# A change to a kernel

A Trainium2 kernel in raw Bass. Each change is traced through the code before it is run; then its result is given, and at the end why.

## The inputs

From the reference program:

~~~python
kernel_name = 'mk_perceiver_d1_seqx_r4_138c11'
~~~

The reference program's inputs, by name, type and shape:

~~~text
x: float32 [32, 64, 256]
ctx_1024: float32 [32, 1601, 256]
L0_xattn_Wq: float32 [256, 256]
L0_xattn_bq: float32 [256]
L0_xattn_Wk: float32 [256, 256]
L0_xattn_bk: float32 [256]
L0_xattn_Wv: float32 [256, 256]
L0_xattn_bv: float32 [256]
L0_xattn_Wp: float32 [256, 256]
L0_xattn_bp: float32 [256]
L0_attn_attn_circuit_params: float32 [16, 16]
L0_attn_ffn_circuit_params: float32 [16]
L0_attn_w1: float32 [1024, 16]
L0_attn_b1: float32 [1024]
L0_attn_w2: float32 [256, 1024]
L0_attn_b2: float32 [256]
L0_attn_gamma1: float32 [256]
L0_attn_beta1: float32 [256]
L0_attn_gamma2: float32 [256]
L0_attn_beta2: float32 [256]
L0_ffn_sg: float32 [704, 256]
L0_ffn_su: float32 [704, 256]
L0_ffn_sd: float32 [256, 704]
L0_ffn_rg: float32 [7, 704, 256]
L0_ffn_ru: float32 [7, 704, 256]
L0_ffn_rd: float32 [7, 256, 704]
L0_ffn_wr: float32 [7, 256]
L0_ffn_rb: float32 [7]
~~~

## The kernel

This version passes the check below. Parts that the changes do not touch are left out, as marked.

~~~python
import numpy as np
from contextlib import ExitStack
import concourse.bass as bass
from concourse import mybir
F32 = mybir.dt.float32
F32R = mybir.dt.float32r
ALU = mybir.AluOpType
ACT = mybir.ActivationFunctionType
AX = mybir.AxisListType
P = 128
B, SQ, D = 32, 64, 256
SK = 1601
H, HD = 16, 16
NC = D // P
PAIRS = H // 2
QK = 4
KQ = 402
SKP = QK * KQ
KLAST = SK - (QK - 1) * KQ
KT = -(-SK // P)
KTL = SK - (KT - 1) * P
TG = -(-KT // 4)
NT = B * SQ // P
KSTEPS = NC * QK
VSTEPS = -(-KT // 2)
STEPS = KSTEPS + VSTEPS
K_ORDER = [("k", i // QK, i % QK) for i in range(KSTEPS)]
V_ORDER = [("v", 2 * i) for i in range(VSTEPS)]
STEP_ORDER = [K_ORDER[0]] + [s for i in range(VSTEPS) for s in (V_ORDER[i], K_ORDER[i + 1])]
SLOT_STEPS = ((0,), (1, 2), (3, 4), (5, 6, 7), (8,), (9, 10), (11, 12), (13, 14))
HALF = PAIRS // NC
STACK = 3 * 32
PIECES = 2
COPIES = 16 * 3 * HALF
SCALE = float(HD) ** 0.5
EPS = 1e-5
FF = 1024
FC = FF // P
E, EI = 7, 704
EC = -(-EI // P)
NEXP = E + 1
TOK = B * SQ
GT = 4
NG = NT // GT
BR = 256
BJ = BR // P
TOPK = 2
NBLK = (TOPK * TOK + E * (BR - 1)) // BR
HEAD = TOK // BR // 2
NALL = NBLK + 2 * HEAD
ZROWS = NBLK * BR // NG
COMBINED_IN = {NALL - 3: range(0, 4), NALL - 2: range(4, 9), NALL - 1: range(9, NT)}
TWO_PI_PARTS = (6.28125, 2.0 * np.pi - 6.28125)
ROUND = 12582912.0
def rows_keys(t):
    return P if t < KT - 1 else KTL
def project_queries(nc, x, wq, bq, ident, q_scr):
    with ExitStack() as ctx:
        sb = lambda n, s, d=F32: ctx.enter_context(nc.sbuf_tensor(n, s, d))
        sem = lambda n: ctx.enter_context(nc.semaphore(n))
        x_sb = sb("q_x", [P, NT, D])
        wq_sb = sb("q_wq", [P, NC, D])
        bq_sb, bq_scaled = sb("q_bq", [P, NC]), sb("q_bqs", [P, NC])
        id_sb = sb("q_id", [P, P])
        stats = sb("q_stats", [P, NT, 6])
        mv = sb("q_mv", [P, NT, 2])
        vare, expo, rstd = sb("q_vare", [P, NT]), sb("q_expo", [P, NT]), sb("q_rstd", [P, NT])
        xT = sb("q_xT", [P, NC, TOK])
        qT = sb("q_qT", [P, 4, 512])
        q_hi = sb("q_hi", [P, NC, TOK], F32R)
        q_lo = sb("q_lo", [P, NC, TOK], F32R)
        ps_t = ctx.enter_context(nc.psum_tensor("q_pst", [P, 4, 512], F32))
        ps_q = ctx.enter_context(nc.psum_tensor("q_psq", [P, 4, 512], F32))
        x_loaded = [sem(f"q_xl{g}") for g in range(NG)]
        w_loaded, stored, bias_ready = sem("q_w_loaded"), sem("q_stored"), sem("q_br")
        stat_done, aggr_done, var_done, pow_set, pow_done, norm_done = (
            sem("q_stat"), sem("q_aggr"), sem("q_var"), sem("q_pset"), sem("q_pow"), sem("q_norm"))
        t_filled, t_copied, q_filled, q_biased, q_hi_done, q_split = (
            sem("q_tf"), sem("q_tc"), sem("q_qf"), sem("q_qb"), sem("q_qh"), sem("q_qs"))
        block = ctx.enter_context(nc.Block())
        cols = lambda g: slice(g * 512, (g + 1) * 512)
        @block.sync
        def _(sp):
            for g in range(NG):
                sp.dma_start(x_sb[:, GT * g:GT * (g + 1), :], x[GT * g:GT * (g + 1)].rearrange("t p d -> p t d")).then_inc(x_loaded[g], 16)
                if g == 0:
                    for dst, src in ((id_sb, ident), (wq_sb, wq), (bq_sb, bq)):
                        sp.dma_start(dst[:], src).then_inc(w_loaded, 16)
            for g in range(NG):
                sp.wait_ge(q_split, NC * (g + 1))
                for i, part in enumerate((q_hi, q_lo)):
                    sp.dma_start(q_scr[i].rearrange("(m p) t -> p m t", p=P)[:, :, cols(g)], part[:, :, cols(g)].bitcast(F32)).then_inc(stored, 16)
            sp.wait_ge(stored, 32 * NG)
        @block.gpsimd
        def _(pool):
            nc.gpsimd.memset(expo[:], -0.5).then_inc(pow_set, 1)
            pool.wait_ge(pow_set, 1)
            for g in range(NG):
                tiles = slice(GT * g, GT * (g + 1))
# ... lines 100 to 102 left out
        def _(dve):
            def sums(g):
# ... lines 105 to 111 left out
                tiles = slice(GT * g, GT * (g + 1))
# ... lines 113 to 118 left out
            def lower(g):
                for m in range(NC):
                    i = NC * g + m
                    dve.wait_ge(q_hi_done, i + 1)
                    nc.vector.tensor_tensor(q_lo[:, m, cols(g)], qT[:, i % 4, :], q_hi[:, m, cols(g)].bitcast(F32), ALU.subtract).then_inc(q_split, 1)
# ... lines 124 to 134 left out
        def _(act):
            act.wait_ge(bias_ready, 1)
            def copy_rows(g):
                for k in range(NC):
                    i = NC * g + k
                    act.wait_ge(t_filled, i + 1)
                    nc.scalar.copy(xT[:, k, cols(g)], ps_t[:, i % 4, :]).then_inc(t_copied, 1)
            copy_rows(0)
            for g in range(NG):
                if g < NG - 1:
                    copy_rows(g + 1)
                for m in range(NC):
                    i = NC * g + m
                    act.wait_ge(q_filled, i + 1)
                    if i >= 4:
                        act.wait_ge(q_split, i - 3)
                    nc.scalar.activation(qT[:, i % 4, :], ps_q[:, i % 4, :], ACT.Identity, bias=bq_scaled[:, m:m + 1], scale=SCALE).then_inc(q_biased, 1)
                    act.wait_ge(q_biased, i + 1)
                    nc.scalar.copy(q_hi[:, m, cols(g)], qT[:, i % 4, :]).then_inc(q_hi_done, 1)
        @block.tensor
        def _(pe):
            pe.wait_ge(w_loaded, 48)
            def turn(g):
                pe.wait_ge(norm_done, GT * (g + 1))
                for k in range(NC):
                    i = g * NC + k
                    if i >= 4:
                        pe.wait_ge(t_copied, i - 3)
                    for j in range(GT):
                        mm = nc.tensor.transpose(ps_t[:, i % 4, j * P:(j + 1) * P],
                                                 x_sb[:, GT * g + j, k * P:(k + 1) * P], id_sb[:])
                    mm.then_inc(t_filled, 1)
            turn(0)
            for g in range(NG):
                if g < NG - 1:
                    turn(g + 1)
                pe.wait_ge(t_copied, NC * (g + 1))
                for m in range(NC):
                    i = g * NC + m
                    if i >= 4:
                        pe.wait_ge(q_biased, i - 3)
                    for k in range(NC):
                        mm = nc.tensor.matmul(ps_q[:, i % 4, :], wq_sb[:, k, m * P:(m + 1) * P],
                                              xT[:, k, cols(g)], start=(k == 0), stop=(k == NC - 1))
                    mm.then_inc(q_filled, 1)
def cross_attention(nc, ctxT, x, q_scr, wk, bk, wv, bv, wp, rows, ident, x1_scr, x1_mv):
    with ExitStack() as ctx:
        sb = lambda n, s, d=F32: ctx.enter_context(nc.sbuf_tensor(n, s, d))
        ps = lambda n, s: ctx.enter_context(nc.psum_tensor(n, s, F32))
        sem = lambda n: ctx.enter_context(nc.semaphore(n))
        raw = sb("a_raw", [P, SKP])
        c_hi, c_lo = sb("a_chi", [P, 2, NC, SKP], F32R), sb("a_clo", [P, 2, NC, SKP], F32R)
        k_hi, k_lo = sb("a_khi", [P, SKP], F32R), sb("a_klo", [P, SKP], F32R)
        k_st = sb("a_kst", [STACK, PAIRS, SKP], F32R)
        v_sb = sb("a_v", [P, 2, KT, D])
        probs = sb("a_probs", [P, 2, SKP])
        pT = sb("a_pT", [P, HALF, KT, P])
        first_ctx = pT[:].rearrange("p j t q -> p (j t q)")[:, 0:2 * NC * SKP].rearrange("p (s k c) -> p s k c", s=2, k=NC)
        w_raw = probs[:, 0, 0:2 * NC * D].rearrange("p (w k d) -> p w k d", w=2, k=NC)
        w_hi, w_lo = sb("a_whi", [P, 2, NC, D], F32R), sb("a_wlo", [P, 2, NC, D], F32R)
        bk_sb, bv_sb = sb("a_bk", [P, NC]), sb("a_bv", [P, NC])
        wp_sb = sb("a_wp", [P, NC, D])
        bp_sb = sb("a_bp", [P, D])
        id_sb = sb("a_id", [P, P])
        bd = sb("a_bd", [STACK, 2, PAIRS, P], F32R)
        own = sb("a_own", [P, 2])
        tick = sb("a_tick", [P, 1])
        nmax = sb("a_nmax", [P, 2, PAIRS])
        esum, rinv = sb("a_esum", [P, 2, PAIRS]), sb("a_rinv", [P, HALF])
        scale = sb("a_sc", [P, HALF, 2, HD])
        scale_T, o_first = sb("a_sT", [P, 2 * SQ]), sb("a_os", [P, SQ])
        oT = sb("a_oT", [P, NC, P])
        x_t = sb("a_x", [P, D])
        x_stats = sb("a_xst", [P, 6])
        ps_s, ps_t, ps_o, ps_k = ps("a_pss", [P, QK, 512]), ps("a_pst", [P, 2, 512]), ps("a_pso", [P, 512]), ps("a_psk", [P, 512])
        w_loaded, w_hi_done, ctx0_hi_done, ctx0_split = sem("a_wl"), sem("a_wh"), sem("a_c0"), sem("a_c0s")
        const_loaded, first_loaded, ctx_loaded, q_loaded, x_loaded = sem("a_cl"), sem("a_fl"), sem("a_ctxl"), sem("a_ql"), sem("a_xl")
        stacked = [[sem(f"a_st{m}{z}") for z in range(PIECES)] for m in range(NC)]
        w_split, ctx_hi_done, ctx_split, bd_zeroed, ticked = sem("a_ws"), sem("a_ch"), sem("a_cs"), sem("a_bz"), sem("a_tk")
        kv_filled, k_hi_done, kv_copied = sem("a_kvf"), sem("a_khd"), sem("a_kvc")
        s_filled, max_ready, probs_ready = sem("a_sf"), sem("a_mr"), sem("a_pr")
        t_filled, t_copied_act, t_copied_dve = sem("a_tf"), sem("a_tca"), sem("a_tcd")
        own_set, sum_inverse, scale_ready, scale_turned, scale_copied = sem("a_ow"), sem("a_sui"), sem("a_sr"), sem("a_stu"), sem("a_sco")
        o_filled, o_scaled_done, o_normed = sem("a_of"), sem("a_od"), sem("a_on")
        y_filled, x1_biased, x1_ready, x1_summed, x1_free = sem("a_yf"), sem("a_xb"), sem("a_x1r"), sem("a_x1s"), sem("a_x1f")
        block = ctx.enter_context(nc.Block())
        first_banks = [ps_k[:]] + [ps_s[:, i, :] for i in range(QK)]
        bank_of = lambda s: ps_o if s % 2 else ps_k
        CONSTS = 5
        @block.sync
        def _(sp):
            def fill_queries(n, slot):
                for i, part in enumerate((0, 0, 1)):
                    for e in range(2):
                        r = 32 * i + HD * e
                        src = q_scr[part, :, bass.ds(n * SQ, SQ)].rearrange("(p e d) t -> e d p t", e=2, d=HD)[e]
                        sp.dma_start(bd[r:r + HD, slot, :, SQ * e:SQ * (e + 1)].bitcast(F32), src).then_inc(q_loaded, 16)
            def stack_keys(n, m, z):
                sp.wait_ge(kv_copied, STEPS * n + STEP_ORDER.index(("k", m, QK // PIECES * (z + 1) - 1)) + 1)
                cols = slice(z * SKP // PIECES, (z + 1) * SKP // PIECES)
                for j in range(HALF):
                    if z == 0 and j > 1 and not (isinstance(n, int) and n == 0):
                        sp.wait_ge(s_filled, PAIRS * (n - 1) + HALF * m + j + 1)
                    for i, part in enumerate((k_hi, k_lo, k_hi)):
                        sp.dma_start(k_st[32 * i:32 * i + 32, HALF * m + j, cols].bitcast(F32),
                                     part[32 * j:32 * j + 32, cols].bitcast(F32)).then_inc(stacked[m][z], 16)
            def load_ctx(n, k):
                sp.dma_start(raw[:], ctxT[bass.ds(n, 1), :, k, :].rearrange("a p s -> p (a s)")).then_inc(ctx_loaded, 16)
            sp.dma_start(w_raw[:, 0], wk).then_inc(w_loaded, 16)
            sp.dma_start(w_raw[:, 1], wv).then_inc(w_loaded, 16)
            sp.dma_start(first_ctx[:, 0], ctxT[0]).then_inc(first_loaded, 16)
            for dst, src in ((bk_sb[:], bk), (bv_sb[:], bv), (wp_sb[:], wp), (bp_sb[:], rows[:, 0]), (id_sb[:], ident)):
                sp.dma_start(dst, src).then_inc(const_loaded, 16)
            sp.wait_ge(bd_zeroed, 1)
            fill_queries(0, 0)
            sp.wait_ge(first_loaded, 16)
            sp.dma_start(first_ctx[:, 1], ctxT[1]).then_inc(first_loaded, 16)
            for m, z in ((0, 0), (0, 1), (1, 0)):
                stack_keys(0, m, z)
            def body(it, first, last):
                for b in range(2):
                    n = 2 * it + b
                    ahead = not (last and b == 1)
                    stack_keys(n, 1, 1)
                    if ahead:
                        if not (first and b == 0):
                            sp.wait_ge(s_filled, PAIRS * n)
                        fill_queries(n + 1, 1 - b)
                    if not last:
                        if not (first and b == 0):
                            sp.wait_ge(ctx_split, NC * (n + 1))
                        load_ctx(n + 2, 0)
                    if b == 0 and not first:
                        sp.wait_ge(x1_free, 16 * it - 15)
                        sp.dma_start(x_t[:], x[bass.ds(it - 1, 1)].rearrange("a p d -> (a p) d")).then_inc(x_loaded, 16)
                    if ahead:
                        stack_keys(n + 1, 0, 0)
                    if not last:
                        sp.wait_ge(ctx_split, NC * (n + 1) + 1)
                        load_ctx(n + 2, 1)
                    if ahead:
                        stack_keys(n + 1, 0, 1)
                    if b == 0 and not first:
                        sp.wait_ge(x1_summed, 2 * it)
                        sp.dma_start(x1_scr[bass.ds(it - 1, 1)].rearrange("a p d -> (a p) d"), x_t[:]).then_inc(x1_free, 16)
                    if ahead:
                        stack_keys(n + 1, 1, 0)
            for it in range(NT):
                body(it, it == 0, it == NT - 1)
            sp.wait_ge(x1_free, 16 * (NT - 1) + 1)
            sp.dma_start(x_t[:], x[NT - 1]).then_inc(x_loaded, 16)
            sp.wait_ge(x1_summed, 2 * NT)
            sp.dma_start(x1_scr[NT - 1], x_t[:]).then_inc(x1_free, 16)
            sp.wait_ge(x1_free, 16 * NT + 1)
        @block.gpsimd
        def _(pool):
            def split_ctx(n, s, k, src):
                nc.gpsimd.tensor_tensor(out=tick[:], in0=tick[:], in1=tick[:], op=ALU.mult).then_inc(ticked, 1)
                nc.gpsimd.tensor_copy(c_hi[:, s, k], src).then_inc(ctx_hi_done, 1)
                pool.wait_ge(ctx_hi_done, NC * (n - 1) + k + 1)
                for q in range(QK):
                    cols = slice(q * KQ, (q + 1) * KQ)
                    last = nc.gpsimd.tensor_tensor(out=c_lo[:, s, k, cols], in0=src[:, cols], in1=c_hi[:, s, k, cols].bitcast(F32), op=ALU.subtract)
                last.then_inc(ctx_split, 1)
            nc.gpsimd.memset(bd[:].bitcast(F32), 0.0).then_inc(bd_zeroed, 1)
            nc.gpsimd.memset(tick[:], 0.0).then_inc(ticked, 1)
            pool.wait_ge(ticked, 1)
            pool.wait_ge(first_loaded, 32)
            for k in range(NC):
                split_ctx(1, 1, k, first_ctx[:, 1, k])
            def body(it):
                for b in range(2):
                    n = 2 * it + b
                    pool.wait_ge(kv_filled, STEPS * (n + 1))
                    for k in range(NC):
                        pool.wait_ge(ctx_loaded, 16 * (NC * n + k + 1))
                        split_ctx(n + 2, b, k, raw[:])
            for it in range(NT - 1):
                body(it)
        @block.scalar
        def _(act):
            def copy_tiles(g, p, i):
                act.wait_ge(t_filled, TG * g + i + 1)
                nc.scalar.copy(pT[:, p % HALF, 4 * i:4 * i + 4, :], ps_t[:, i % 2, :].rearrange("p (t q) -> p t q", q=P)).then_inc(t_copied_act, 1)
            def exponentials(g, b, p):
                act.wait_ge(max_ready, g + 1)
                pr = probs[:, p % 2, 0:SK]
                nc.scalar.activation(pr, pr, ACT.Exp, bias=nmax[:, b, p:p + 1], scale=-1.0,
                                     accum_out=esum[:, b, p:p + 1]).then_inc(probs_ready, 1)
            act.wait_ge(w_loaded, 32)
            nc.scalar.copy(w_hi[:], w_raw).then_inc(w_hi_done, 1)
            act.wait_ge(first_loaded, 16)
            for k in range(NC):
                nc.scalar.copy(c_hi[:, 0, k, :], first_ctx[:, 0, k, :]).then_inc(ctx0_hi_done, 1)
            def body(it, first):
                for b in range(2):
                    n = 2 * it + b
                    for p in range(PAIRS):
                        g = PAIRS * n + p
                        prev = not first or b > 0 or p > 0
                        if prev:
                            copy_tiles(g - 1, (p - 1) % PAIRS, 0)
                            copy_tiles(g - 1, (p - 1) % PAIRS, 1)
                            if p % HALF == 0:
                                copy_tiles(g - 1, (p - 1) % PAIRS, 2)
                        exponentials(g, b, p)
                        if prev and p % HALF > 0:
                            copy_tiles(g - 1, (p - 1) % PAIRS, 2)
            for it in range(NT):
                body(it, it == 0)
            g = PAIRS * B - 1
            for i in range(3):
                copy_tiles(g, PAIRS - 1, i)
        @block.vector
        def _(dve):
            def take_scores(g, b, p, behind):
                dve.wait_ge(s_filled, g + 1)
                if behind:
                    dve.wait_ge(t_filled, TG * (g - 1))
                nc.vector.tensor_scalar(probs[:, p % 2, :].rearrange("p (b k) -> p b k", b=QK), ps_s[:, :, 0:KQ], -1.0, None,
                                        ALU.mult, ALU.min, accum_out=nmax[:, b, p:p + 1]).then_inc(max_ready, 1)
            def copy_step(n, slot, s, bank):
                dve.wait_ge(kv_filled, STEPS * n + s + 1)
                kind, *at = STEP_ORDER[s]
                if kind == "k":
                    m, q = at
                    if q % (QK // PIECES) == 0:
                        z = q // (QK // PIECES)
                        if m == 1:
                            dve.wait_ge(stacked[0][z], COPIES * (n + 1))
                        elif not (isinstance(n, int) and n == 0):
                            dve.wait_ge(stacked[1][z], COPIES * n)
                    hi, lo = (t[:, q * KQ:(q + 1) * KQ] for t in (k_hi, k_lo))
                    nc.vector.tensor_scalar(hi, bank[:, 0:KQ], bk_sb[:, m:m + 1], None, ALU.add).then_inc(k_hi_done, 1)
                    dve.wait_ge(k_hi_done, KSTEPS * n + QK * m + q + 1)
                    nc.vector.scalar_tensor_tensor(out=lo, in0=bank[:, 0:KQ], scalar=bk_sb[:, m:m + 1], in1=hi.bitcast(F32),
                                                   op0=ALU.add, op1=ALU.subtract).then_inc(kv_copied, 1)
                else:
                    t = at[0]
                    if t < KT - 1:
                        nc.vector.tensor_copy(v_sb[:, slot, t:t + 2, :], bank[:, :].rearrange("p (t d) -> p t d", t=2)).then_inc(kv_copied, 1)
                    else:
                        nc.vector.tensor_copy(v_sb[0:KTL, slot, t, :], bank[0:KTL, 0:D]).then_inc(kv_copied, 1)
            def copy_tail(g, p):
                dve.wait_ge(t_filled, TG * (g + 1))
                nc.vector.tensor_copy(pT[0:KTL, p % HALF, KT - 1, :], ps_t[0:KTL, (TG - 1) % 2, 0:P]).then_inc(t_copied_dve, 1)
            def copy_scale(w):
                dve.wait_ge(scale_turned, w + 1)
                nc.vector.tensor_copy(scale_T[:], ps_t[:, (TG - 1) % 2, P:2 * P]).then_inc(scale_copied, 1)
            def spread_scale(w, pairs, b, h):
                dve.wait_ge(probs_ready, pairs)
                nc.vector.reciprocal(rinv[:], esum[:, b, HALF * h:HALF * (h + 1)]).then_inc(sum_inverse, 1)
                dve.wait_ge(sum_inverse, w + 1)
                nc.vector.tensor_tensor(scale[:], rinv[:].unsqueeze(2).unsqueeze(3).to_broadcast([P, HALF, 2, HD]),
                                        own[:].unsqueeze(1).unsqueeze(3).to_broadcast([P, HALF, 2, HD]), ALU.mult).then_inc(scale_ready, 1)
            def normalise(w, b, h):
                dve.wait_ge(scale_copied, w + 1)
                dve.wait_ge(o_filled, w + 1)
                nc.vector.tensor_tensor(o_first[:], ps_o[:, 0:SQ], scale_T[:, 0:SQ], ALU.mult).then_inc(o_scaled_done, 1)
                nc.vector.tensor_tensor(ps_o[:, P:P + SQ], ps_o[:, SQ:P], scale_T[:, SQ:P], ALU.mult).then_inc(o_scaled_done, 1)
                dve.wait_ge(o_scaled_done, 2 * w + 2)
                nc.vector.scalar_tensor_tensor(out=oT[:, h, SQ * b:SQ * (b + 1)], in0=ps_o[:, P:P + SQ], scalar=bv_sb[:, h:h + 1],
                                               in1=o_first[:], op0=ALU.add, op1=ALU.add).then_inc(o_normed, 1)
            def residual(t):
                dve.wait_ge(x_loaded, 16 * (t + 1))
                nc.vector.tensor_tensor(x_t[:], x_t[:], bp_sb[:], ALU.add).then_inc(x1_biased, 1)
                dve.wait_ge(x1_biased, t + 1)
                dve.wait_ge(y_filled, t + 1)
                nc.vector.tensor_tensor(x_t[:], ps_t[:, 1, D:2 * D], x_t[:], ALU.add).then_inc(x1_ready, 1)
                dve.wait_ge(x1_ready, t + 1)
                nc.vector.bn_stats(out=x_stats[:], in_=x_t[:]).then_inc(x1_summed, 1)
                dve.wait_ge(x1_summed, 2 * t + 1)
                nc.vector.bn_aggr(out=x1_mv[:, t, :], in_=x_stats[:]).then_inc(x1_summed, 1)
            nc.vector.memset(own[:], 0.0).then_inc(own_set, 1)
            dve.wait_ge(own_set, 1)
            nc.vector.memset(own[0:SQ, 0:1], 1.0).then_inc(own_set, 1)
            nc.vector.memset(own[SQ:P, 1:2], 1.0).then_inc(own_set, 1)
            nc.vector.memset(x_t[:], 0.0).then_inc(x1_free, 1)
            dve.wait_ge(own_set, 3)
            dve.wait_ge(w_hi_done, 1)
            nc.vector.tensor_tensor(w_lo[:], w_raw, w_hi[:].bitcast(F32), ALU.subtract).then_inc(w_split, 1)
            for k in range(NC):
                dve.wait_ge(ctx0_hi_done, k + 1)
                nc.vector.tensor_tensor(c_lo[:, 0, k, :], first_ctx[:, 0, k, :], c_hi[:, 0, k, :].bitcast(F32), ALU.subtract).then_inc(ctx0_split, 1)
            dve.wait_ge(const_loaded, 16 * CONSTS)
            for s in range(STEPS):
                copy_step(0, 0, s, first_banks[s % (QK + 1)])
            def body(it, first, last):
                for b in range(2):
                    n = 2 * it + b
                    ahead = not (last and b == 1)
                    for p in range(PAIRS):
                        g = PAIRS * n + p
                        prev = not first or b > 0 or p > 0
                        h, of = (1, 1 - b) if p == 0 else (0, b)
                        w = 2 * n - 1 if p == 0 else 2 * n
                        if p % HALF == 0 and prev:
                            spread_scale(w, g, of, h)
                        take_scores(g, b, p, not first or b > 0 or p > 1)
                        if p % HALF == 0:
                            if ahead:
                                copy_step(n + 1, 1 - b, SLOT_STEPS[p][0], ps_k)
                            if prev:
                                copy_scale(w)
                                copy_tail(g - 1, (p - 1) % PAIRS)
                                if b == 0 and p == HALF and not first:
                                    residual(it - 1)
                                normalise(w, of, h)
                        else:
                            steps = SLOT_STEPS[p] if ahead else ()
                            for s in steps[0:1]:
                                copy_step(n + 1, 1 - b, s, bank_of(s))
                            copy_tail(g - 1, (p - 1) % PAIRS)
# ... lines 448 to 451 left out
            spread_scale(2 * B - 1, PAIRS * B, 1, 1)
            copy_scale(2 * B - 1)
            copy_tail(PAIRS * B - 1, PAIRS - 1)
# ... lines 455 to 457 left out
        def _(pe):
# ... lines 459 to 477 left out
            def step_ahead(n, slot, s, it, first):
# ... lines 479 to 481 left out
                elif s == SLOT_STEPS[HALF + 1][0]:
# ... lines 483 to 487 left out
                    mm = nc.tensor.matmul(ps_s[:, q, 0:KQ], bd[:, b, p, :], k_st[:, p, q * KQ:(q + 1) * KQ], start=True, stop=True)
                mm.then_inc(s_filled, 1)
            def turn(g, p, i, behind):
                if i >= 2:
                    pe.wait_ge(t_copied_act, 3 * g + i - 1)
                elif behind:
                    pe.wait_ge(t_copied_act if i == 0 else t_copied_dve, 3 * g if i == 0 else g)
                for t in range(4 * i, min(4 * i + 4, KT)):
                    r = rows_keys(t)
                    mm = nc.tensor.transpose(ps_t[0:r, i % 2, (t % 4) * P:(t % 4 + 1) * P],
                                             probs[:, p % 2, t * P:t * P + r], id_sb[:])
                mm.then_inc(t_filled, 1)
            def turn_scale(w):
                pe.wait_ge(scale_ready, w + 1)
                nc.tensor.transpose(ps_t[:, (TG - 1) % 2, P:2 * P], scale[:].rearrange("p j e d -> p (j e d)"), id_sb[:]).then_inc(scale_turned, 1)
            def weigh(g, b, h):
                pe.wait_ge(t_copied_act, 3 * g - 1)
                for t in range(KT):
                    if t == 8:
                        pe.wait_ge(t_copied_act, 3 * g)
                    if t == KT - 1:
                        pe.wait_ge(t_copied_dve, g)
                    r = rows_keys(t)
                    for j in range(HALF):
                        p = HALF * h + j
                        mm = nc.tensor.matmul(ps_o[32 * j:32 * j + 32, 0:P], v_sb[0:r, b, t, 32 * p:32 * p + 32], pT[0:r, j, t, :],
                                              start=(t == 0), stop=(t == KT - 1))
                mm.then_inc(o_filled, 1)
            def project_out(t):
                pe.wait_ge(o_normed, 4 * t + 4)
                for e in range(NC):
                    mm = nc.tensor.matmul(ps_t[:, 1, D:2 * D], oT[:, e, :], wp_sb[:, e, :], start=(e == 0), stop=(e == NC - 1))
                mm.then_inc(y_filled, 1)
            pe.wait_ge(const_loaded, 16 * CONSTS)
            pe.wait_ge(w_split, 1)
            pe.wait_ge(ctx0_split, NC)
            for s in range(STEPS):
                if s > QK:
                    pe.wait_ge(kv_copied, s - QK)
                step(0, 0, s, first_banks[s % (QK + 1)])
            pe.wait_ge(kv_copied, STEPS)
            def body(it, first, last):
                for b in range(2):
                    n = 2 * it + b
                    ahead = not (last and b == 1)
                    pe.wait_ge(q_loaded, 96 * (n + 1))
                    for p in range(PAIRS):
                        g = PAIRS * n + p
                        prev = not first or b > 0 or p > 0
                        many = not first or b > 0 or p > 1
                        if p % HALF == 0:
                            for piece in stacked[p // HALF]:
                                pe.wait_ge(piece, COPIES * (n + 1))
                            if prev:
                                pe.wait_ge(max_ready, g)
                            scores(b, p)
                            if prev:
                                pe.wait_ge(probs_ready, g)
                                turn(g - 1, (p - 1) % PAIRS, 0, many)
                                turn(g - 1, (p - 1) % PAIRS, 1, many)
                            if ahead:
                                if p == 0:
                                    pe.wait_ge(ctx_split, NC * (n + 1))
                                step_ahead(n + 1, 1 - b, SLOT_STEPS[p][0], it, first)
                            if prev:
                                turn(g - 1, (p - 1) % PAIRS, 2, many)
                                turn(g - 1, (p - 1) % PAIRS, 3, many)
                                h, of = (1, 1 - b) if p == 0 else (0, b)
                                w = 2 * n - 1 if p == 0 else 2 * n
                                if b == 0 and p == HALF and not first:
                                    project_out(it - 1)
                                turn_scale(w)
                                if ahead and p == HALF:
                                    pe.wait_ge(kv_copied, STEPS * (n + 1) + SLOT_STEPS[HALF - 1][-1] + 1)
                                elif p == 0:
                                    pe.wait_ge(kv_copied, STEPS * (n + 1) - 1)
                                else:
                                    pe.wait_ge(o_normed, w)
                                weigh(g, of, h)
                        else:
                            steps = SLOT_STEPS[p] if ahead else ()
                            pe.wait_ge(max_ready, g)
                            scores(b, p)
                            pe.wait_ge(probs_ready, g)
                            turn(g - 1, p - 1, 0, many)
                            if b == 0 and p == HALF + 1 and not first:
                                pe.wait_ge(x1_ready, it)
                            turn(g - 1, p - 1, 1, many)
                            if steps:
                                step_ahead(n + 1, 1 - b, steps[0], it, first)
                            turn(g - 1, p - 1, 2, many)
                            turn(g - 1, p - 1, 3, many)
                            for s in steps[1:]:
                                step_ahead(n + 1, 1 - b, s, it, first)
            for it in range(NT):
                body(it, it == 0, it == NT - 1)
            g = PAIRS * B - 1
            pe.wait_ge(probs_ready, g + 1)
            for i in range(TG):
                turn(g, PAIRS - 1, i, True)
            turn_scale(2 * B - 1)
            pe.wait_ge(o_normed, 2 * B - 1)
            weigh(g + 1, 1, 1)
            project_out(NT - 1)
class Chain:
    def __init__(self, eng, sem):
        self.eng, self.sem, self.n = eng, sem, 0
    def __call__(self, ins):
        self.n += 1
        ins.then_inc(self.sem, 1)
        return self.n
    def wait(self, n=None):
        self.eng.wait_ge(self.sem, self.n if n is None else n)
def circuit_ffn(nc, x1_scr, x1_mv, rows, w1, b1, w2, wr, rb, ident, x2_scr, rows_scr, top_scr, wgt_scr):
    with ExitStack() as ctx:
        sb = lambda n, s, d=F32: ctx.enter_context(nc.sbuf_tensor(n, s, d))
        ps = lambda n, s: ctx.enter_context(nc.psum_tensor(n, s, F32))
        sem = lambda n: ctx.enter_context(nc.semaphore(n))
        x1, u, a, t, c, heads = (sb(f"f_{n}", [P, NT, D]) for n in ("x1", "u", "a", "t", "c", "hd"))
        row, ffn_row = sb("f_rows", [P, 6, D]), sb("f_frow", [P, D])
        q_row = sb("f_qrow", [P, 2, HD])
        stats, mv, vare, expo, rstd = sb("f_st", [P, NT, 6]), sb("f_mv", [P, NT, 2]), sb("f_va", [P, NT]), sb("f_ex", [P, NT]), sb("f_rs", [P, NT])
        scale, shift = sb("f_scl", [P, NT]), sb("f_sft", [P, NT])
        half_pi = sb("f_hp", [P, 1])
        qx, qn, qc, q_heads, qs = (sb(f"f_{n}", [P, NT, HD]) for n in ("qx", "qn", "qc", "qhd", "qs"))
        qt = sb("f_qt", [P, NT, 3, HD], F32R)
        w1_raw, w1_sb = sb("f_w1r", [3 * HD, FF]), sb("f_w1", [3 * HD, FF], F32R)
        b1_sb, w2_sb = sb("f_b1", [P, FC]), sb("f_w2", [P, FC, D])
        wr_sb, rb_sb, id_sb = sb("f_wr", [P, NC, E]), sb("f_rb", [P, E]), sb("f_id", [P, P])
        qT, hT = sb("f_qT", [3 * HD, TOK], F32R), sb("f_hT", [P, 2, FC, 512])
        xT = sb("f_xT", [P, NT // 2, 2 * NC, P])
        lg, pr, rank, cmp, tiny = sb("f_lg", [P, NT, E]), sb("f_pr", [P, NT, E]), sb("f_rk", [P, NT, E]), sb("f_cmp", [P, NT, E]), sb("f_ty", [P, NT])
        top, wgt = sb("f_top", [P, TOPK, NT, E]), sb("f_wgt", [P, TOPK, NT])
        ps_q, ps_h, ps_f, ps_x, ps_l = ps("f_psq", [3 * HD, 512]), ps("f_psh", [P, 2, 512]), ps("f_psf", [P, 2, 512]), ps("f_psx", [P, 2, 512]), ps("f_psl", [P, 512])
        zero = sb("f_zero", [P, D])
        zeroed, loaded, expo_set, consts_set, stored, dv = sem("f_ze"), sem("f_ld"), sem("f_es"), sem("f_cs"), sem("f_st"), sem("f_dv")
        GROUPS = ((0, 2), (2, 2), (4, 4), (8, 4), (12, 2), (14, 2))
        UNITS = NT // 2
        units_to = lambda g: (GROUPS[g][0] + GROUPS[g][1]) // 2
        group_of = [g for g, (_, n) in enumerate(GROUPS) for _ in range(n // 2)]
        x1_loaded = [sem(f"f_xl{g}") for g in range(len(GROUPS))]
        var_done, rstd_done, scale_set, centred = ([sem(f"f_{n}{i}") for i in range(4)] for n in ("vd", "rd", "ss", "ce"))
        rounded, reduced, heads_zeroed, absolute, cosines = sem("f_ro"), sem("f_re"), sem("f_hz"), sem("f_ab"), sem("f_co")
        w1_split, q_angle, q_cosines, q_ready = sem("f_w1s"), sem("f_qa"), sem("f_qc"), sem("f_qr")
        qt_filled, qt_copied, h_filled, h_copied, f_filled, f_added = sem("f_qf"), sem("f_qtc"), sem("f_hf"), sem("f_hc"), sem("f_ff"), sem("f_fa")
        x2_ready = sem("f_x2")
        xt_filled, xt_copied, l_filled, exp_in, exp_done, plan_ready = sem("f_xf"), sem("f_xc"), sem("f_lf"), sem("f_ei"), sem("f_ed"), sem("f_mr")
        block = ctx.enter_context(nc.Block())
        G1, B1, FB, G2, B2 = 1, 2, 3, 4, 5
        order = lambda text: [(s, int(i)) for s, i in (z.split(".") for z in text.split())]
        DVE_ORDER = order(
            "round.0 reduce.0 rows.0 round.1 reduce.1 round.2 reduce.2 residual.0 residual.1 scale1.0 round.3 q_angles.0 affine.0 circuit.0 residual.2 scale1.1 "
            "reduce.3 scale1.2 q_angles.1 round.4 q_angles.2 circuit.1 circuit.2 residual.3 add.0 sums.0 scale1.3 round.5 reduce.4 reduce.5 q_angles.3 affine.1 "
            "affine.2 circuit.3 residual.4 residual.5 add.1 scale1.4 scale2.0 scale1.5 sums.1 add.2 second.0 scale2.1 q_angles.4 q_angles.5 second.1 add.3 "
            "circuit.4 circuit.5 sums.2 affine.3 affine.4 affine.5 scale3.0 scale2.2 scale3.1 add.4 second.2 scale3.2 add.5 sums.3 scale2.3 second.3 add.6 sums.4 "
# ... lines 643 to 659 left out
        tiles = lambda g: slice(GROUPS[g][0], sum(GROUPS[g]))
        each = lambda g: range(GROUPS[g][0], sum(GROUPS[g]))
        unit = lambda i: slice(2 * i, 2 * i + 2)
# ... lines 663 to 701 left out
        def _(dve):
# ... lines 703 to 726 left out
            v(nc.vector.tensor_scalar(scale[:], rstd[:], 1.0 / (2.0 * np.pi), None, ALU.mult))
            nc.vector.scalar_tensor_tensor(out=shift[:], in0=x1_mv[:, :, 0], scalar=-1.0, in1=scale[:], op0=ALU.mult, op1=ALU.mult).then_inc(scale_set[0], 1)
# ... lines 729 to 790 left out
            v(nc.vector.tensor_reduce(tiny[:], pr[:], AX.X, ALU.add))
            v(nc.vector.reciprocal(tiny[:], tiny[:]))
            v(nc.vector.tensor_tensor(pr[:], pr[:], bt(tiny[:]), ALU.mult))
            for e in range(E):
                if e < E - 1:
                    ch(nc.vector.tensor_tensor(cmp[:, :, e + 1:], pr[:, :, e + 1:], bt(pr[:, :, e], E - 1 - e), ALU.is_gt))
                if e > 0:
                    ch(nc.vector.tensor_tensor(cmp[:, :, 0:e], pr[:, :, 0:e], bt(pr[:, :, e], e), ALU.is_ge))
# ... lines 799 to 803 left out
            for k in range(TOPK):
                v(nc.vector.tensor_tensor(cmp[:], pr[:], top[:, k], ALU.mult))
                v(nc.vector.tensor_reduce(wgt[:, k], cmp[:], AX.X, ALU.add))
            v(nc.vector.tensor_tensor(tiny[:], wgt[:, 0], wgt[:, 1], ALU.add))
            v(nc.vector.reciprocal(tiny[:], tiny[:]))
            nc.vector.tensor_tensor(wgt[:], wgt[:], tiny[:].unsqueeze(1).to_broadcast([P, TOPK, NT]), ALU.mult).then_inc(plan_ready, 1)
        @block.scalar
        def _(act):
            def centre(g, n, out, src, by):
                act.wait_ge(scale_set[n], g + 1 if n else 1)
                for i in each(g):
                    last = nc.scalar.activation(out[:, i, :], src[:, i, :], ACT.Identity, bias=shift[:, i:i + 1], scale=by[:, i:i + 1])
                last.then_inc(centred[n], 1)
            act.wait_ge(consts_set, 1)
            for stage, g in ACT_ORDER:
                f = lambda z: flat(z, g)
                if stage == "angle":
                    act.wait_ge(x1_loaded[g], 16)
                    centre(g, 0, u, x1, scale)
                elif stage == "cos":
# ... lines 824 to 827 left out
                    nc.scalar.activation(by_head(heads, g)[:, :, 0], by_head(t, g)[:, :, 0], ACT.Sin, bias=half_pi[:, 0:1], scale=-2.0 * np.pi)
                    nc.scalar.activation(by_head(c, g)[:, :, 1:HD], by_head(t, g)[:, :, 1:HD], ACT.Sin, bias=half_pi[:, 0:1],
                                         scale=-2.0 * np.pi).then_inc(cosines, 1)
                elif stage == "centre1":
                    centre(g, 1, a, t, rstd)
                elif stage == "q_cos":
                    act.wait_ge(q_angle, g + 1)
                    nc.scalar.activation(q_heads[:, tiles(g), 0], qn[:, tiles(g), 0], ACT.Sin, bias=half_pi[:, 0:1], scale=-2.0 * np.pi)
                    nc.scalar.activation(qc[:, tiles(g), 1:HD], qn[:, tiles(g), 1:HD], ACT.Sin, bias=half_pi[:, 0:1],
                                         scale=-2.0 * np.pi).then_inc(q_cosines, 1)
# ... lines 838 to 841 left out
                elif stage == "relu":
# ... lines 843 to 847 left out
                    nc.scalar.activation(hT[:, g % 2, j, 0:n * P], ps_h[:, i % 2, 0:n * P], ACT.Relu, bias=b1_sb[:, j:j + 1]).then_inc(h_copied, 1)
# ... lines 849 to 856 left out
            nc.scalar.activation(pr[:], lg[:], ACT.Exp).then_inc(exp_done, 1)
# ... lines 858 to 906 left out
def experts(nc, x2_scr, rows_scr, top_scr, wgt_scr, ys_scr, wgu, wd, ident, tri, blocks, out):
    with ExitStack() as ctx:
        sb = lambda n, s, d=F32: ctx.enter_context(nc.sbuf_tensor(n, s, d))
        ps = lambda n, s: ctx.enter_context(nc.psum_tensor(n, s, F32))
        sem = lambda n: ctx.enter_context(nc.semaphore(n))
# ... lines 912 to 943 left out
        HALVES = (slice(0, 3 * 2 * P), slice(3 * 2 * P, 2 * EI))
# ... lines 945 to 1039 left out
        def _(dve):
# ... lines 1041 to 1048 left out
            def split_gu(w, s, z):
                dve.wait_ge(gu_hi_done, 2 * w + z + 1)
                cols = HALVES[z]
                nc.vector.tensor_tensor(gu_lo[:, s, :, cols], gu_raw[:, s, :, cols], gu_hi[:, s, :, cols].bitcast(F32),
# ... lines 1053 to 1064 left out
            def split_h(b, s, c):
                i = EC * b + c
                dve.wait_ge(h_hi_done, i + 1)
                r = slice(0, P if c < EC - 1 else REST)
# ... lines 1069 to 1160 left out
        def _(act):
# ... lines 1162 to 1164 left out
            def split_gu(w, s, z, nth):
                if z == 0:
                    act.wait_ge(gu_loaded[s], 16 * nth)
                cols = HALVES[z]
                nc.scalar.copy(gu_hi[:, s, :, cols], gu_raw[:, s, :, cols]).then_inc(gu_hi_done, 1)
            def gate(b, s, c):
# ... lines 1171 to 1174 left out
                r = slice(0, P if c < EC - 1 else REST)
                nc.scalar.activation(silu[r, c % 2, :], ps_gu[r, (EC * s + c) % 4, 0:BR], ACT.Silu).then_inc(silu_done, 1)
            def split_h(b, s, c):
# ... lines 1178 to 1181 left out
                r = slice(0, P if c < EC - 1 else REST)
# ... lines 1183 to 1224 left out
        def _(pe):
# ... lines 1226 to 1237 left out
            def gate_up(b, s, c):
# ... lines 1239 to 1242 left out
                for half in range(2 if c < EC - 1 else 1):
                    cols = slice((2 * c + half) * P, (2 * c + half + 1) * P)
                    for k in range(NC):
                        mm = three(bank[:, half * BR:(half + 1) * BR], [z[:, w, k, cols] for z in (gu_hi, gu_lo)],
# ... lines 1247 to 1252 left out
            def down(b, s):
# ... lines 1254 to 1262 left out
                for j in range(BJ):
                    for c in range(EC):
                        if j == 0 and c == EC - 1:
                            pe.wait_ge(h_split, EC * (b + 1))
                        r = slice(0, P if c < EC - 1 else REST)
# ... lines 1268 to 1311 left out
def kernel(**inputs):
# ... lines 1313 to 1318 left out
    ctx = np.concatenate([ctx, np.repeat(ctx[:, -1:], SKP - SK, axis=1)], axis=1)
    pad = EC * P - EI
    def gate_up(g, u):
        cut = EI - EI % P
# ... lines 1323 to 1353 left out
~~~

## The check

Each version is built for the chip and then run in the instruction-level simulator with its race detector on. The run must end, and the outputs must be finite and agree with the reference within bounds. A version can fail by a data race, a semaphore race, a deadlock, NaN or inf, wrong values, a read of memory that it has not written, or a refusal by the build. The simulator fills memory that was never written with NaN and refuses most reads of bytes that still belong to an earlier tile.

## Change 1, to the kernel above

~~~diff
--- before.py
+++ after.py
@@ -30,7 +30,7 @@
 SLOT_STEPS = ((0,), (1, 2), (3, 4), (5, 6, 7), (8,), (9, 10), (11, 12), (13, 14))
 HALF = PAIRS // NC
 STACK = 3 * 32
-PIECES = 2
+PIECES = 1
 COPIES = 16 * 3 * HALF
 SCALE = float(HD) ** 0.5
 EPS = 1e-5
@@ -249,13 +249,12 @@
             fill_queries(0, 0)
             sp.wait_ge(first_loaded, 16)
             sp.dma_start(first_ctx[:, 1], ctxT[1]).then_inc(first_loaded, 16)
-            for m, z in ((0, 0), (0, 1), (1, 0)):
-                stack_keys(0, m, z)
+            stack_keys(0, 0, 0)
             def body(it, first, last):
                 for b in range(2):
                     n = 2 * it + b
                     ahead = not (last and b == 1)
-                    stack_keys(n, 1, 1)
+                    stack_keys(n, 1, 0)
                     if ahead:
                         if not (first and b == 0):
                             sp.wait_ge(s_filled, PAIRS * n)
@@ -267,18 +266,14 @@
                     if b == 0 and not first:
                         sp.wait_ge(x1_free, 16 * it - 15)
                         sp.dma_start(x_t[:], x[bass.ds(it - 1, 1)].rearrange("a p d -> (a p) d")).then_inc(x_loaded, 16)
-                    if ahead:
-                        stack_keys(n + 1, 0, 0)
                     if not last:
                         sp.wait_ge(ctx_split, NC * (n + 1) + 1)
                         load_ctx(n + 2, 1)
-                    if ahead:
-                        stack_keys(n + 1, 0, 1)
                     if b == 0 and not first:
                         sp.wait_ge(x1_summed, 2 * it)
                         sp.dma_start(x1_scr[bass.ds(it - 1, 1)].rearrange("a p d -> (a p) d"), x_t[:]).then_inc(x1_free, 16)
                     if ahead:
-                        stack_keys(n + 1, 1, 0)
+                        stack_keys(n + 1, 0, 0)
             for it in range(NT):
                 body(it, it == 0, it == NT - 1)
             sp.wait_ge(x1_free, 16 * (NT - 1) + 1)
~~~

### Trace

1. The hunks, in order.
 - `PIECES = 1`: each `stacked[m]` holds one semaphore, and `cols` in `stack_keys` becomes all `SKP` = 1608 columns of `k_hi`, `k_lo` and `k_st`. The `kv_copied` target moves to the last k step of m. The test in `copy_step` becomes `q % 4 == 0`.
 - Prologue: three `stack_keys` calls become `stack_keys(0, 0, 0)`.
 - Head of the SP body: `stack_keys(n, 1, 1)` becomes `stack_keys(n, 1, 0)`.
 - Tail of the SP body: the two calls for (n+1, 0) between the x load and the x1 store go. One `stack_keys(n + 1, 0, 0)` takes the place of `stack_keys(n + 1, 1, 0)`, after the x1 store.

2. Constants. KT = 13, VSTEPS = 7, KSTEPS = 8, STEPS = 15. `STEP_ORDER` has k(0,0..3) at 0, 2, 4, 6 and k(1,0..3) at 8, 10, 12, 14. `COPIES` = 16·3·4 = 192, and one full `stack_keys` issues 4·3 DMAs of 16, which is 192. The counts agree.

3. Is `k_st` overwritten while scores still read it? `z == 0 and j > 1` now covers the whole row for j = 2, 3, with `s_filled >= 8(n-1) + 4m + j + 1`. For j = 0, 1 the wait on `kv_copied` must serve. For m = 0 the target is 15n + 7. Step 6 is copied in slot p = 3, after `take_scores` waited on `s_filled` for pairs 0 to 3. For m = 1 the target is 15n + 15, whose copy is in slot 7. The old reads are finished in both cases.

4. Are `k_hi` and `k_lo` rewritten while DMAs still read them? In `copy_step`, q = 0 with m = 1 waits `stacked[0][0] >= 192(n+1)`, and m = 0 waits `stacked[1][0] >= 192n`. Each DMA reads all columns and the wait stands ahead of the first write, so the full count covers every engine's share. Closed.

5. Prologue run. DVE step 8 of batch 0 waits `stacked[0][0] >= 192`. SP reaches `stack_keys(0, 0, 0)` after `bd_zeroed` and `first_loaded`, and needs `kv_copied >= 7`, which steps 0 to 6 give. Then `stack_keys(0, 1, 0)` needs 15. This start makes progress.

6. it = 0, b = 0 (n = 0). SP loads ctx 2; its second load needs `ctx_split >= 3`, which Pool supplies after `kv_filled >= 15`. The x1 block is skipped (`first`). `stack_keys(1, 0, 0)` needs `kv_copied >= 22`, reached in slot 3, and DVE slot 4 waits `stacked[0][0] >= 384`, which follows. For b = 1 (n = 1), `stack_keys(1, 1, 0)` needs 30, `ctx_split >= 4` and 5 come from Pool, and `stack_keys(2, 0, 0)` needs 37. Nothing blocks.

7. it = 1, b = 0 (n = 2), the first trip with the x1 block. After `stack_keys(2, 1, 0)`, the query fill and the first ctx load (`ctx_split >= 6`), the x load passes on `x1_free >= 1` from the memset, and the second ctx load follows at `ctx_split >= 7`. SP then meets `sp.wait_ge(x1_summed, 2 * it)`, a target of 2, ahead of `stack_keys(n + 1, 0, 0)`. Who raises `x1_summed` to 2? Only `residual(0)`, which DVE calls at `b == 0 and p == HALF and not first`, that is n = 2, p = 4.

8. DVE at n = 2, p = 4 runs `take_scores`, then `copy_step(n + 1, 1 - b, SLOT_STEPS[p][0], ps_k)` with s = 8, k(1,0) of batch 3, and only afterwards `residual(it - 1)`. That copy waits `stacked[0][0] >= 192·4 = 768`. Batches 0 to 2 give 576; the last 192 come from `stack_keys(3, 0, 0)`, which SP issues only after `x1_summed >= 2`. DVE waits on SP and SP waits on DVE. Before the change both m = 0 calls stood ahead of the `x1_summed` wait, so no such loop existed.

9. Can another engine break the cycle? Increments of `stacked[0][0]` come only from SP, and those of `x1_summed` only from `residual`. Both waits sit in their engine's own program order, so no schedule slips past. Later trips with b = 0 have the same shape and are not reached.

10. Weighing. Steps 3 to 6 leave the memory ordering sound in the batches that run. The loop in steps 7 and 8 is certain at the third batch. The forecast is a hang, SP and DVE waiting on each other.

Verdict before the run: it deadlocks (chance of passing: 2 in 100).

### Result

The version deadlocked.

~~~text
DeadlockException: Deadlock detected!
simulate(): machine quiescent with 47 timeline(s) still parked — deadlock:
  core 0 I-1770: parked on SemWait { wait: SyncWait { sync_type: semaphore, id: 135, ant_name: Some("a_kvf"), wait_mode: sem_ge_imm, wait_value: Some(60), wait_reg: None }, receive_overhead_ns: 8 }
  core 0 I-2398: parked on SemWait { wait: SyncWait { sync_type: semaphore, id: 141, ant_name: Some("a_tf"), wait_mode: sem_ge_imm, wait_value: Some(81), wait_reg: None }, receive_overhead_ns: 8 }
[cut]
~~~

## Trying a fix

Steps 7 and 8 found it. Both printed waits are downstream: `a_kvf` 60 is Pool's for n = 3, and `a_tf` 81 is ACT's `copy_tiles` for g = 20, the pair n = 2, p = 4. The full-row stack must precede the `x1_summed` wait.

~~~diff
--- before.py
+++ after.py
@@ -270,9 +270,9 @@
                         sp.wait_ge(ctx_split, NC * (n + 1) + 1)
                         load_ctx(n + 2, 1)
+                    if ahead:
+                        stack_keys(n + 1, 0, 0)
                     if b == 0 and not first:
                         sp.wait_ge(x1_summed, 2 * it)
                         sp.dma_start(x1_scr[bass.ds(it - 1, 1)].rearrange("a p d -> (a p) d"), x_t[:]).then_inc(x1_free, 16)
-                    if ahead:
-                        stack_keys(n + 1, 0, 0)
             for it in range(NT):
                 body(it, it == 0, it == NT - 1)
~~~

The stack no longer stands behind `x1_summed`; its own waits are `kv_copied` 15(n+1)+7 and `s_filled` up to 8n+4, both reached by slot 3, so slot 4's copy can run and `residual` follows. The m = 1 stack stays at the next body's head, where slot 7 supplies 15(n+2). Each row still gives 192 counts. The remaining risk is a race that the hang hid, since later batches have not run; the waits on `stacked` and `s_filled` appear to cover it. Chance of passing: 91 in 100.

The patched version passed the check.

The run confirms that all batches end without a deadlock or a reported race; the patched version was not run on a chip. The patch cures the fault and keeps `PIECES = 1`. It gives up one part of the change: the stack's place after the x1 store. The forecast's "both reached by slot 3" rests on left-out lines for the copy of step 6.

## Why change 1 failed

The rule comes from the code: SP and DVE each run their own stream in program order, so SP must not wait for an increment that DVE issues only behind a wait whose own increment SP issues later in its stream. Before the change, both m = 0 pieces for batch n + 1 were issued ahead of the `x1_summed` wait.

A chip would hang too (not run): the Trainium skill's DMA page says a DMA's semaphore wait happens on the issuing sequencer before dispatch.

The trace in hindsight. The forecast was right, and by the real cause. Steps 7 and 8 decided it, and they hold. Recounted, the targets 7, 15, 22, 30, 37, 384 and 768 all hold. Step 3's "Step 6 is copied in slot p = 3" rests on left-out lines for the second and third steps of a slot; the printed `SLOT_STEPS` supports it and the verdict does not need it. The failing run settles that batches 0 and 1 run through, since ACT was parked at n = 2, p = 5. The patched version's pass, with the same full-row pieces in all batches, agrees with the ordering argued in steps 3 and 4.

To carry over. When a load or copy is moved later in one engine's stream, list every wait it now stands behind, and check whether the increment for that wait comes, directly or through another engine, only after a wait for the moved load or copy. Check this in each kind of trip where that wait runs, since a conditional wait may first run in a later trip.
